# A change to a kernel

A Trainium2 kernel in raw Bass. Each change is traced through the code before it is run; then its result is given, and at the end why.

## The inputs

From the reference program:

~~~python
kernel_name = 'mk_macaron_d1_jaxref_r8_828cc2'
~~~

The reference program's inputs, by name, type and shape:

~~~text
L0_attn_x: float32 [2, 1024, 128]
L0_attn_W_q: float32 [128, 128]
L0_attn_W_k: float32 [128, 128]
L0_attn_W_v: float32 [128, 128]
L0_attn_W_o: float32 [128, 128]
L0_ffn_w_gate: float32 [352, 128]
L0_ffn_w_up: float32 [352, 128]
L0_ffn_w_down: float32 [128, 352]
~~~

## The kernel

This version passes the check below. Parts that the changes do not touch are left out, as marked.

~~~python
from contextlib import ExitStack
import numpy as np
import concourse.bass as bass
from concourse import mybir
ALU = mybir.AluOpType
ACT = mybir.ActivationFunctionType
AX = mybir.AxisListType
F32 = mybir.dt.float32
BF16 = mybir.dt.bfloat16
U32 = mybir.dt.uint32
I32 = mybir.dt.int32
P = 128
B, L, D = 2, 1024, 128
NT = L // P
H, DH = 16, 8
F = 352
QB = 16
G = 4
NG = H // G
FP = 88
FJ = 2 * F // FP
FK = [128, 128, F - 256]
# ... lines 23 to 29 stand in the diff
KS = KR + 3
VG = G * DH
VB = NG * NT * VG
# ... lines 33 to 38 left out
class Chain:
    def __init__(self, engine, sem):
        self.engine, self.sem, self.before, self.n = engine, sem, 0, 0
        engine.sem_clear(sem)
    def wait(self, lane=0):
        if self.n:
            self.engine.wait_ge(self.sem, self.before + lane + 1)
    def step(self, lanes, op):
        for k, lane in enumerate(lanes):
            self.wait(k)
            op(lane).then_inc(self.sem, 1)
        self.before, self.n = self.n, self.n + len(lanes)
def program(nc, x, wgu, wd, wqkv, wo, rope, ident, ident16, ones16, out):
    ctx = ExitStack()
    with ctx:
        def sb(name, shape, dt=F32):
            return ctx.enter_context(nc.sbuf_tensor(name, shape, dt))
        def sem(name):
            return ctx.enter_context(nc.semaphore(name))
        parts_dram = nc.dram_tensor("parts_dram", [2, B * H * HR, L], BF16, kind="Internal").ap()
        shift_dram = nc.dram_tensor("shift_dram", [3, B * H, L], BF16, kind="Internal").ap()
        X = sb("X", [P, (B * NT + 3) * D])
# ... lines 61 to 67 left out
        id32 = sb("id32", [P, P])
        id16 = sb("id16", [P, P], BF16)
        minus_half = sb("minus_half", [P, 1])
        eps = sb("eps", [P, 1])
        wt0 = sb("wt0", [P, FJ * D])
        wt1 = sb("wt1", [P, FJ * D])
        wscale = sb("wscale", [P, 2, 64])
        stats = sb("stats", [P, NS, 6])
        moments = sb("moments", [P, NS, 2])
# ... lines 77 to 82 stand in the diff
        th = sb("th", [P, NS, F])
        hq = sb("hq", [P, NS, F])
        hT = sb("hT", [P, NS, 3, D])
        qk_cos = sb("qk_cos", [P, NS, 2 * D])
        qk_sin = sb("qk_sin", [P, NS, 2 * D])
        rest = sb("rest", [P, NS, 2 * D])
        parts = sb("parts", [P, NS, 2 * H, 3, DH], BF16)
# ... lines 90 to 95 left out
        V = sb("V", [P, B * VB])
# ... lines 97 to 102 left out
        A = sb("A", [P, B * NT * D])
# ... lines 104 to 107 left out
        row_max16 = sb("row_max16", [P, 3, NT], BF16)
        ps = [ctx.enter_context(nc.psum_tensor(f"ps{i}", [P, 2, 512], F32)) for i in range(4)]
        x_loaded, w_loaded, const_loaded = sem("x_loaded"), sem("w_loaded"), sem("const_loaded")
# ... lines 111 to 116 stand in the diff
        th_ready, hq_ready, hT_psum, hT_ready, y_ready = sem("th_ready"), sem("hq_ready"), sem("hT_psum"), sem("hT_ready"), sem("y_ready")
        x_updated = sem("x_updated")
        moments2_ready, rstd2_ready = sem("moments2_ready"), sem("rstd2_ready")
        xn2_ready, xn2T_psum, xn2T_ready, qkv_ready = sem("xn2_ready"), sem("xn2T_psum"), sem("xn2T_ready"), sem("qkv_ready")
        qk_ready, v_copied, split_chain, parts_ready = sem("qk_ready"), sem("v_copied"), sem("split_chain"), sem("parts_ready")
        partsT_psum, partsT_ready, parts_stored = sem("partsT_psum"), sem("partsT_ready"), sem("parts_stored")
        ops_loaded, vop_ready = [sem("ops_loaded0"), sem("ops_loaded1")], sem("vop_ready")
        scores_ready, probs_ready, pv_done = sem("scores_ready"), sem("probs_ready"), sem("pv_done")
        o_copied, oT_psum, o_chain, attn_ready = sem("o_copied"), sem("oT_psum"), sem("o_chain"), sem("attn_ready")
        aT_psum, aT_ready, ao_ready = sem("aT_psum"), sem("aT_ready"), sem("ao_ready")
        out_stored = sem("out_stored")
        zeros_ready, rstd2_chain, staged = sem("zeros_ready"), sem("rstd2_chain"), sem("staged")
        squares_ready, norms_ready = sem("squares_ready"), sem("norms_ready")
        norm_max_ready, norm_maxT_psum, norm_top_ready = sem("norm_max_ready"), sem("norm_maxT_psum"), sem("norm_top_ready")
        choice_ready = sem("choice_ready")
        head_loaded = [sem(f"head_loaded{b}") for b in range(B)]
        head_scores = [sem(f"head_scores{b}") for b in range(B)]
        head_maxima = [sem(f"head_maxima{b}") for b in range(B)]
        head_split, head_stored = [sem(f"head_split{b}") for b in range(B)], [sem(f"head_stored{b}") for b in range(B)]
        head_chain = sem("head_chain")
        block = ctx.enter_context(nc.Block())
        def tile(at):
# ... lines 139 to 151 stand in the diff
                                                        ALU.bitwise_and, ALU.bitwise_or))
            chain.step(lanes, lambda a: v.tensor_scalar(a[5], a[5], 1.5, 2.0 ** 22, ALU.max, ALU.mult))
            chain.step(lanes, lambda a: v.scalar_tensor_tensor(out=a[4], in0=a[4], scalar=PRED, in1=a[5],
                                                               op0=ALU.mult, op1=ALU.add))
# ... lines 156 to 180 stand in the diff
        def a_copy(e, f, s, bank):
            e.wait_ge(xqT_psum, f + 1)
            copy_on(e, xT[:, s, :], bank[:, 0:P]).then_inc(xqT_ready, 1)
        def a_gate(pe, f, s, bank):
            pe.wait_ge(xqT_ready, f + 1)
            pe.matmul(bank[:, 0:F], xT[:, s, :], wguT[:, 0:F], start=True, stop=True).then_inc(g_ready, 1)
        def a_up(pe, f, s, bank):
            pe.matmul(bank[:, 0:F], xT[:, s, :], wguT[:, F:2 * F], start=True, stop=True).then_inc(u_ready, 1)
# ... lines 189 to 206 stand in the diff
                last = pe.transpose(bank[0:kk, k * P:(k + 1) * P], hq[:, s, k * P:k * P + kk], id32[:, :])
            last.then_inc(hT_psum, 1)
        def b_copy(e, f, s, bank):
            e.wait_ge(hT_psum, f + 1)
            copy_on(e, hT[:, s, 0:2, :], bank[:, 0:2 * P].rearrange("p (k n) -> p k n", k=2)).then_inc(hT_ready, 1)
            copy_on(e, hT[0:FK[2], s, 2, :], bank[0:FK[2], 2 * P:3 * P]).then_inc(hT_ready, 1)
        def b_down(pe, f, s, bank):
            pe.wait_ge(hT_ready, 2 * f + 2)
            for k, kk in enumerate(FK):
                last = pe.matmul(bank[:, 0:D], hT[0:kk, s, k, :], wdT[0:kk, k, :], start=(k == 0), stop=(k == 2))
            last.then_inc(y_ready, 1)
        def b_residual(v, at, f, bank):
            v.wait_ge(y_ready, f + 1)
            return v.scalar_tensor_tensor(out=X[:, tile(at)], in0=bank[:, 0:D], scalar=0.25, in1=X[:, tile(at)],
                                          op0=ALU.mult, op1=ALU.add)
# ... lines 222 to 235 stand in the diff
        def c_project(pe, f, s, bank):
            pe.wait_ge(xn2T_ready, f + 1)
            pe.matmul(bank[:, 0:3 * D], xT2[:, s, :], wqkv_sb[:, :], start=True, stop=True).then_inc(qkv_ready, 1)
        def d_rope(v, b, t, f, s, bank):
            c = Chain(v, d_chain)
# ... lines 241 to 251 left out
            dst = V[:, bass.ds(b * VB, VB)].rearrange("p (g c) -> p g c", g=NG)[:, :, bass.ds(t * VG, VG)]
            v.tensor_copy(dst, bank[:, 2 * D:3 * D].rearrange("p (g c) -> p g c", g=NG)).then_inc(v_copied, 1)
            v.wait_ge(d_chain, 3)
            v.tensor_tensor(qk_cos[:, s, :], qk_cos[:, s, :], qk_sin[:, s, :], ALU.add).then_inc(qk_ready, 1)
        def d_norms(v, i, f, s):
            v.wait_ge(squares_ready, f + 1)
            v.tensor_reduce(norms[:, bass.ds(i, 1), :].rearrange("p a h -> p (a h)"),
                            qk_sin[:, s, :].rearrange("p (h d) -> p h d", d=DH), AX.X, ALU.add).then_inc(norms_ready, 1)
# ... lines 260 to 272 stand in the diff
            c.wait()
            g.tensor_copy(part(2), wide(rest)).then_inc(parts_ready, 1)
            g.wait_ge(norms_ready, f + 1)
            g.tensor_tensor(shift16[:, s, :], norms[:, bass.ds(i, 1), 0:H].rearrange("p a h -> p (a h)"),
                            minus_half[:, 0:1].to_broadcast([P, H]), ALU.mult).then_inc(parts_ready, 1)
        def d_transpose(pe, f, s, bank):
            pe.wait_ge(parts_ready, 2 * f + 2)
            dst = bank.bitcast(BF16)
            rows = parts[:, s, :, :, :].rearrange("p h k d -> p (h k d)")
            for k in range(2 * RT):
                pe.transpose(dst[:, k * P:(k + 1) * P], rows[:, k * P:(k + 1) * P], id16[:, :])
            pe.transpose(dst[0:H, 2 * RT * P:(2 * RT + 1) * P], shift16[:, s, :], id16[:, :]).then_inc(partsT_psum, 1)
        def d_copy(a, i, f, bank):
            a.wait_ge(partsT_psum, f + 1)
            src = bank.bitcast(BF16)
            a.copy(partsT[:, bass.ds(i, 1), :, :].rearrange("p o k n -> p (o k) n"),
                   src[:, 0:2 * RT * P].rearrange("p (k n) -> p k n", n=P)).then_inc(partsT_ready, 1)
            a.copy(shiftT[:, bass.ds(i, 1), :].rearrange("p o n -> p (o n)"),
                   src[0:H, 2 * RT * P:(2 * RT + 1) * P]).then_inc(partsT_ready, 1)
        def d_store(sp, b, t, i):
            sp.wait_ge(partsT_ready, 2 * i + 2)
            cols = bass.ds(t * P, P)
            src = partsT[:, bass.ds(i, 1), :, :].rearrange("p o k n -> p (o k) n")
            for qk in range(2):
                dst = parts_dram[qk, bass.ds(b * (H * HR), H * HR), cols].rearrange("(k p) n -> p k n", p=P)
                sp.dma_start(dst, src[:, qk * RT:(qk + 1) * RT, :]).then_inc(parts_stored, 16)
            dst = shift_dram[0, bass.ds(b * H, H), cols]
            sp.dma_start(dst, shiftT[:, bass.ds(i, 1), :].rearrange("p o n -> p (o n)")).then_inc(parts_stored, 16)
        def w_stage(g, i, s):
            g.tensor_copy(A_stage[:, s, :], A[:, tile(i)]).then_inc(staged, 1)
        def w_transpose(pe, i, s, bank):
            pe.wait_ge(staged, i + 1)
            pe.transpose(bank[:, 0:P], A_stage[:, s, :], id32[:, :]).then_inc(aT_psum, 1)
        def w_copy(a, i, s, bank):
            a.wait_ge(aT_psum, i + 1)
            a.copy(xT2[:, s, :], bank[:, 0:P]).then_inc(aT_ready, 1)
        def w_project(pe, i, s, bank):
            pe.wait_ge(aT_ready, i + 1)
            pe.matmul(bank[:, 0:D], xT2[:, s, :], wo_sb[:, :], start=True, stop=True).then_inc(ao_ready, 1)
        def w_residual(v, at, i, s, bank):
# ... lines 313 to 327 stand in the diff
        misc = ps[3]
        @block.sync
        def _(sp):
            for b in range(B):
                sp.dma_start(X[:, (1 + b * NT) * D:(1 + (b + 1) * NT) * D],
                             x[b].rearrange("(p t) d -> p (t d)", t=NT)).then_inc(x_loaded, 16)
            sp.dma_start(wgu_sb[:, :].rearrange("p (j k) -> p j k", j=FJ),
                         wgu.rearrange("(j p) k -> p j k", p=FP)).then_inc(w_loaded, 16)
            sp.dma_start(wd_sb[:, :], wd).then_inc(w_loaded, 16)
            sp.wait_ge(zeros_ready, 1)
            for k in range(1, 3):
# ... lines 339 to 347 stand in the diff
                    return view.rearrange("(h r) n -> r h n", r=HR)[r0:r0 + count]
                for j in range(3):
# ... lines 350 to 353 left out
                sp.dma_start(Qop[par][KR:KS, :, :], shift_dram[:, bass.ds(n * G, G), :]).then_inc(ops_loaded[par], 16)
# ... lines 355 to 369 left out
            for b in range(B):
# ... lines 371 to 394 left out
                if b == 1:
                    sp.wait_ge(x_updated, NT)
                    dst = out[0].rearrange("(p t) d -> p (t d)", t=NT)
                    sp.dma_start(dst[:, 0:(NT - 1) * D], X[:, D:NT * D]).then_inc(out_stored, 16)
# ... lines 399 to 409 stand in the diff
        @block.gpsimd
        def _(g):
            g.memset(zeros16[:, :], 0.0).then_inc(zeros_ready, 1)
            g.memset(minus_half[:, :], -0.5).then_inc(consts_set, 1)
            g.memset(eps[:, :], EPS).then_inc(consts_set, 1)
            g.memset(X[:, 0:D], 0.0).then_inc(consts_set, 1)
            g.memset(X[:, (B * NT + 1) * D:(B * NT + 3) * D], 0.0).then_inc(consts_set, 1)
            for par in range(2):
# ... lines 418 to 439 stand in the diff
                g.tensor_copy(Vop[par][:, :, :, 0:DH], src).then_inc(vop_ready, 1)
            g.wait_ge(v_copied, NT)
            with g.Fori(0, 2) as m:
                for k in range(PER_LOOP):
                    if k % 2 == 0:
                        group_v(m * 2 + k // 2, k // 2)
                    U = m * PER_LOOP + k
# ... lines 447 to 450 left out
            g.wait_ge(v_copied, B * NT)
            g.wait_ge(attn_ready, ATTN_FREE + UNITS)
            with g.Fori(0, 2) as m:
                for k in range(PER_LOOP):
                    if k % 2 == 0:
                        group_v(m * 2 + (NG + k // 2), k // 2)
                    U = m * PER_LOOP + k
# ... lines 458 to 501 stand in the diff
                                ALU.max).then_inc(norm_max_ready, 1)
                v.wait_ge(norm_maxT_psum, b + 1)
                v.tensor_reduce(norm_top[:, b:b + 1], misc[0:1, 1, 0:P], AX.X, ALU.max).then_inc(norm_top_ready, 1)
# ... lines 505 to 537 left out
            with v.Fori(0, 2) as m:
                for k in range(PER_LOOP):
                    U = m * PER_LOOP + k
                    c_apply(v, U + (NT + 1), U + NT, k % 2)
                    if k:
                        copy_o(U - 1, (k - 1) % 2)
                    c_copy(v, U + NT, k % 2, misc[:, 1, :])
                    a_copy(v, U + (NT + 1), (k + 1) % 2, misc[:, 0, :])
# ... lines 546 to 553 stand in the diff
                    c_normalise(v, U + (NT + 2), U + (NT + 1), (k + 1) % 2, misc[:, 1, :])
                copy_o(m * PER_LOOP + (PER_LOOP - 1), 1)
                divide(0, 0, m * 2 + 1, m * PER_LOOP + (PER_LOOP - 1), 1)
            choose_shift(1)
            a_copy(v, B * NT + 1, 1, misc[:, 0, :])
            with v.Fori(0, 2) as m:
                for k in range(PER_LOOP):
                    U = m * PER_LOOP + k
# ... lines 562 to 589 stand in the diff
            a.dma_start(wqkv_sb[:, :], wqkv).then_inc(const_loaded, 16)
            a.dma_start(rope_sb[:, :], rope).then_inc(const_loaded, 16)
# ... lines 592 to 594 left out
            for h in range(2):
                a.copy(wguT[:, h * F:(h + 1) * F], ps[0][:, h, 0:F]).then_inc(wT_copied, 1)
# ... lines 597 to 614 stand in the diff
                if pr == 0:
                    a.wait_ge(pv_done, n0 * (2 * NT) + (k * NT + st + 1))
# ... lines 617 to 619 left out
            with a.Fori(0, 2) as m:
                for k in range(PER_LOOP):
                    U = m * PER_LOOP + k
# ... lines 623 to 629 left out
            with a.Fori(0, 2) as m:
                for k in range(PER_LOOP):
                    U = m * PER_LOOP + k
                    for st in range(NT):
                        exps(m * 2 + NG, k, st, 0)
                        if st == 0:
                            b_tanh(a, U + (B * NT + 1), (k + 1) % 2, misc[:, 0, :])
                        if st == 2:
                            w_copy(a, U, k % 2, misc[:, 1, :])
# ... lines 639 to 656 stand in the diff
            pe.wait_ge(wq_ready, 1)
            for j in range(FJ):
                last = pe.transpose(ps[0][:, j // 4, (j % 4) * FP:(j % 4 + 1) * FP], wgu_sb[:, j * D:(j + 1) * D],
                                    id32[0:FP, 0:FP])
            last.then_inc(wT_psum, 1)
            pe.wait_ge(wq_ready, 2)
            for k, kk in enumerate(FK):
# ... lines 664 to 688 stand in the diff
                pe.wait_ge(choice_ready, b + 1)
                with pe.If(pe.value_load(by_maximum[0:1, b:b + 1]) > 0):
                    with pe.Fori(0, H) as h:
                        pe.wait_ge(head_loaded[b], h * (16 * 12) + 16 * 12)
                        for t in range(NT):
                            if t >= 2:
                                pe.wait_ge(head_maxima[b], h * NT + (t - 1))
                            for q in range(2):
                                last = pe.matmul(ps[t % 2][:, q, :], Qop[0][0:KR, 0, t * P:(t + 1) * P],
# ... lines 698 to 774 left out
            with pe.Fori(0, 2) as m:
                def after(k, st):
# ... lines 777 to 786 left out
                    if st == 6:
                        pe.wait_ge(moments_ready, f + 2)
                        b_down(pe, f, sf, b1)
                        a_transpose(pe, f + 1, si, b0)
                    if st == 7:
                        a_gate(pe, f + 1, si, b0)
# ... lines 793 to 815 stand in the diff
    bf16 = mybir.dt.np(BF16)
    halves = np.arange(D).reshape(H, DH // 2, 2).transpose(0, 2, 1).reshape(-1)
# ... lines 818 to 840 left out
~~~

## The check

Each version is built for the chip and then run in the instruction-level simulator with its race detector on. The run must end, and the outputs must be finite and agree with the reference within bounds. A version can fail by a data race, a semaphore race, a deadlock, NaN or inf, wrong values, a read of memory that it has not written, or a refusal by the build. The simulator fills memory that was never written with NaN and refuses most reads of bytes that still belong to an earlier tile.

## Change 1, to the kernel above

~~~diff
--- before.py
+++ after.py
@@ -23,7 +23,7 @@
 QT = 4
 QC = QT * P
 SLOTS = 2
-NS = 4
+NS = 2
 KR = 9 * DH
 HR = 3 * DH
 RT = H * HR // P
@@ -77,6 +77,12 @@
         rstd = sb("rstd", [P, NS, 2])
         bscale = sb("bscale", [P, NS, 2, 32])
         xn = sb("xn", [P, NS, D])
+        stats2 = sb("stats2", [P, NS, 6])
+        moments2 = sb("moments2", [P, NS, 2])
+        rstd2 = sb("rstd2", [P, NS, 2])
+        xn2 = sb("xn2", [P, NS, D])
+        magic_a = sb("magic_a", [P, NS, D])
+        bscale_a = sb("bscale_a", [P, NS, 2, D // QB])
         magic = sb("magic", [P, NS, F])
         xT = sb("xT", [P, NS, D])
         xT2 = sb("xT2", [P, NS, D])
@@ -111,6 +117,7 @@
         w_chain, wq_ready, wT_psum, wT_copied = sem("w_chain"), sem("wq_ready"), sem("wT_psum"), sem("wT_copied")
         consts_set = sem("consts_set")
         a_chain, b_chain, c_chain, d_chain = sem("a_chain"), sem("b_chain"), sem("c_chain"), sem("d_chain")
+        xn_ready = sem("xn_ready")
         moments_ready, rstd_chain, rstd_ready = sem("moments_ready"), sem("rstd_chain"), sem("rstd_ready")
         xq_ready, xqT_psum, xqT_ready, g_ready = sem("xq_ready"), sem("xqT_psum"), sem("xqT_ready"), sem("g_ready")
         u_ready, gu_used = sem("u_ready"), sem("gu_used")
@@ -139,13 +146,13 @@
             return bass.ds(at * D, D)
         def copy_on(engine, out, in_):
             return engine.copy(out, in_) if engine is nc.scalar else engine.tensor_copy(out, in_)
-        def quantise(v, chain, lanes, n, floor, ready):
+        def quantise(v, chain, lanes):
             def blocks(t):
                 return t.rearrange("p (b k) -> p b k", k=QB)
             def wide(a):
-                return a.unsqueeze(2).to_broadcast([a.shape[0], n // QB, QB])
+                return a.unsqueeze(2).to_broadcast([a.shape[0], a.shape[1], QB])
             chain.step(lanes, lambda a: v.tensor_reduce(a[2], blocks(a[0]), AX.X, ALU.max, apply_absolute_value=True))
-            chain.step(lanes, lambda a: v.tensor_scalar(a[2], a[2], 1.0 / 6.0, floor, ALU.mult, ALU.max))
+            chain.step(lanes, lambda a: v.tensor_scalar(a[2], a[2], 1.0 / 6.0, a[6], ALU.mult, ALU.max))
             chain.step(lanes, lambda a: v.reciprocal(a[3], a[2]))
             chain.step(lanes, lambda a: v.tensor_tensor(blocks(a[4]), blocks(a[0]), wide(a[3]), ALU.mult))
             chain.step(lanes, lambda a: v.tensor_scalar(a[5].bitcast(U32), a[4].bitcast(U32), EXP_BITS, HALF_BIT,
@@ -156,25 +163,33 @@
             chain.step(lanes, lambda a: v.tensor_tensor(a[4], a[4], a[5], ALU.subtract))
             for k, a in enumerate(lanes):
                 chain.wait(k)
-                v.tensor_tensor(blocks(a[1]), blocks(a[4]), wide(a[2]), ALU.mult).then_inc(ready, 1)
-        def stats_of(v, chain, at, s, ready):
-            chain.step([0], lambda _: v.bn_stats(stats[:, s, :], X[:, tile(at)]))
-            chain.wait()
-            v.bn_aggr(moments[:, s, :], stats[:, s, :]).then_inc(ready, 1)
+                v.tensor_tensor(blocks(a[1]), blocks(a[4]), wide(a[2]), ALU.mult).then_inc(a[7], 1)
         def a_stats(v, at, s):
-            stats_of(v, Chain(v, a_chain), at, s, moments_ready)
-        def a_quantise(v, tiles):
             c = Chain(v, a_chain)
-            v.wait_ge(rstd_ready, tiles[-1][1] + 1)
-            c.step(tiles, lambda t: v.tensor_scalar(xn[:, t[2], :], X[:, tile(t[0])], moments[:, t[2], 0:1],
-                                                    rstd[:, t[2], 1:2], ALU.subtract, ALU.mult))
-            quantise(v, c, [(xn[:, s, :], xn[:, s, :], bscale[:, s, 0, 0:D // QB], bscale[:, s, 1, 0:D // QB],
-                             xn[:, s, :], magic[:, s, 0:D]) for _, _, s in tiles], D, 1e-12, xq_ready)
-        def pool_rstd(g, f, s, stats_ready, chain, ready):
+            c.step([0], lambda _: v.bn_stats(stats[:, s, :], X[:, tile(at)]))
+            c.wait()
+            v.bn_aggr(moments[:, s, :], stats[:, s, :]).then_inc(moments_ready, 1)
+        def a_lane(s):
+            return (xn[:, s, :], xn[:, s, :], bscale_a[:, s, 0, :], bscale_a[:, s, 1, :], xn[:, s, :], magic_a[:, s, :],
+                    1e-12, xq_ready)
+        def b_lane(s):
+            n = F // QB
+            return (th[:, s, :], hq[:, s, :], bscale[:, s, 0, 0:n], bscale[:, s, 1, 0:n], th[:, s, :], magic[:, s, :],
+                    2e-12, hq_ready)
+        def a_normalise(v, at, f, s):
+            v.wait_ge(rstd_ready, f + 1)
+            v.tensor_scalar(xn[:, s, :], X[:, tile(at)], moments[:, s, 0:1], rstd[:, s, 1:2],
+                            ALU.subtract, ALU.mult).then_inc(xn_ready, 1)
+        def a_quantise(v, at, f, s):
+            c = Chain(v, a_chain)
+            a_normalise(v, at, f, s)
+            v.wait_ge(xn_ready, f + 1)
+            quantise(v, c, [a_lane(s)])
+        def pool_rstd(g, f, s, m, r, stats_ready, chain, ready):
             g.wait_ge(stats_ready, f + 1)
-            g.tensor_tensor(rstd[:, s, 0:1], moments[:, s, 1:2], eps[:, :], ALU.add).then_inc(chain, 1)
+            g.tensor_tensor(r[:, s, 0:1], m[:, s, 1:2], eps[:, :], ALU.add).then_inc(chain, 1)
             g.wait_ge(chain, f + 1)
-            g.tensor_tensor(rstd[:, s, 1:2], rstd[:, s, 0:1], minus_half[:, :], ALU.pow).then_inc(ready, 1)
+            g.tensor_tensor(r[:, s, 1:2], r[:, s, 0:1], minus_half[:, :], ALU.pow).then_inc(ready, 1)
         def a_transpose(pe, f, s, bank):
             pe.wait_ge(xq_ready, f + 1)
             pe.transpose(bank[:, 0:P], xn[:, s, :], id32[:, :]).then_inc(xqT_psum, 1)
@@ -189,18 +204,27 @@
         def b_tanh(a, f, s, bank):
             a.wait_ge(g_ready, f + 1)
             a.activation(th[:, s, :], bank[:, 0:F], ACT.Tanh, scale=0.5).then_inc(th_ready, 1)
-        def b_hidden(v, tiles):
-            c = Chain(v, b_chain)
-            v.wait_ge(th_ready, tiles[-1][0] + 1)
-            v.wait_ge(u_ready, tiles[-1][0] + 1)
-            c.step(tiles, lambda t: v.scalar_tensor_tensor(out=th[:, t[1], :], in0=th[:, t[1], :], scalar=1.0,
-                                                           in1=t[2][:, 0, 0:F], op0=ALU.add, op1=ALU.mult))
-            for k, (f, s, banks) in enumerate(tiles):
-                c.wait(k)
-                v.tensor_tensor(th[:, s, :], th[:, s, :], banks[:, 1, 0:F], ALU.mult).then_inc(gu_used, 1)
-            v.wait_ge(gu_used, tiles[-1][0] + 1)
-            quantise(v, c, [(th[:, s, :], hq[:, s, :], bscale[:, s, 0, 0:F // QB], bscale[:, s, 1, 0:F // QB],
-                             th[:, s, :], magic[:, s, :]) for _, s, _ in tiles], F, 2e-12, hq_ready)
+        def b_products(v, c, f, s, banks):
+            v.wait_ge(th_ready, f + 1)
+            c.step([0], lambda _: v.scalar_tensor_tensor(out=th[:, s, :], in0=th[:, s, :], scalar=1.0,
+                                                         in1=banks[:, 0, 0:F], op0=ALU.add, op1=ALU.mult))
+            v.wait_ge(u_ready, f + 1)
+            c.wait()
+            v.tensor_tensor(th[:, s, :], th[:, s, :], banks[:, 1, 0:F], ALU.mult).then_inc(gu_used, 1)
+        def b_hidden(v, f, s, banks):
+            b_products(v, Chain(v, b_chain), f, s, banks)
+            c = Chain(v, a_chain)
+            v.wait_ge(gu_used, f + 1)
+            quantise(v, c, [b_lane(s)])
+        def b_hidden_a_quantise(v, f, s, banks, at2, f2, s2, between=None):
+            b_products(v, Chain(v, b_chain), f, s, banks)
+            a_normalise(v, at2, f2, s2)
+            if between:
+                between()
+            c = Chain(v, a_chain)
+            v.wait_ge(gu_used, f + 1)
+            v.wait_ge(xn_ready, f2 + 1)
+            quantise(v, c, [b_lane(s), a_lane(s2)])
         def b_transpose(pe, f, s, bank):
             pe.wait_ge(hq_ready, f + 1)
             for k, kk in enumerate(FK):
@@ -222,14 +246,16 @@
         def c_normalise(v, at, f, s, bank):
             c = Chain(v, c_chain)
             c.step([0], lambda _: b_residual(v, at, f, bank))
-            stats_of(v, c, at, s, moments2_ready)
+            c.step([0], lambda _: v.bn_stats(stats2[:, s, :], X[:, tile(at)]))
+            c.wait()
+            v.bn_aggr(moments2[:, s, :], stats2[:, s, :]).then_inc(moments2_ready, 1)
         def c_apply(v, at, f, s):
             v.wait_ge(rstd2_ready, f + 1)
-            v.tensor_scalar(xn[:, s, :], X[:, tile(at)], moments[:, s, 0:1], rstd[:, s, 1:2],
+            v.tensor_scalar(xn2[:, s, :], X[:, tile(at)], moments2[:, s, 0:1], rstd2[:, s, 1:2],
                             ALU.subtract, ALU.mult).then_inc(xn2_ready, 1)
         def c_transpose(pe, f, s, bank):
             pe.wait_ge(xn2_ready, f + 1)
-            pe.transpose(bank[:, 0:P], xn[:, s, :], id32[:, :]).then_inc(xn2T_psum, 1)
+            pe.transpose(bank[:, 0:P], xn2[:, s, :], id32[:, :]).then_inc(xn2T_psum, 1)
         def c_copy(e, f, s, bank):
             e.wait_ge(xn2T_psum, f + 1)
             copy_on(e, xT2[:, s, :], bank[:, 0:P]).then_inc(xn2T_ready, 1)
@@ -260,13 +286,15 @@
         def d_squares(g, f, s):
             g.wait_ge(qk_ready, f + 1)
             g.tensor_tensor(qk_sin[:, s, :], qk_cos[:, s, :], qk_cos[:, s, :], ALU.mult).then_inc(squares_ready, 1)
-        def d_split(g, i, f, s):
-            c = Chain(g, split_chain)
+        def d_split(g, i, f, s, between=None):
             def part(k):
                 return parts[:, s, :, k, :]
             def wide(t):
                 return t[:, s, :].rearrange("p (h d) -> p h d", d=DH)
+            c = Chain(g, split_chain)
             c.step([0], lambda _: g.tensor_copy(part(0), wide(qk_cos)))
+            if between:
+                between()
             c.step([0], lambda _: g.tensor_tensor(wide(rest), wide(qk_cos), part(0), ALU.subtract))
             c.step([0], lambda _: g.tensor_copy(part(1), wide(rest)))
             c.step([0], lambda _: g.tensor_tensor(wide(rest), wide(rest), part(1), ALU.subtract))
@@ -313,15 +341,16 @@
             c = Chain(v, a_chain)
             v.wait_ge(ao_ready, i + 1)
             c.step([0], lambda _: v.tensor_tensor(X[:, tile(at)], X[:, tile(at)], bank[:, 0:D], ALU.add))
-            stats_of(v, c, at, s, moments_ready)
-        def pair(p):
-            return 2 * p, 2 * p + 1
-        def skewed(stages):
-            for step in range(NS // 2 + len(stages) - 1):
-                for lag, stage in enumerate(stages):
-                    if 0 <= step - lag < NS // 2:
-                        stage(step - lag)
-        ROUNDS = NT // NS
+            c.step([0], lambda _: v.bn_stats(stats[:, s, :], X[:, tile(at)]))
+            c.wait()
+            v.bn_aggr(moments[:, s, :], stats[:, s, :]).then_inc(moments_ready, 1)
+        def over_tiles(engine, step, first, last):
+            for t in range(first, 2):
+                step(t, t % 2)
+            with engine.Fori(0, last // 2 - 1) as r:
+                for k in range(2):
+                    step(r * 2 + (2 + k), k)
+        LAST_F = B * NT + NT + 2
         ATTN_FREE = 2
         UNITS = 2 * NG
         PER_LOOP = 4
@@ -339,9 +368,8 @@
                 sp.dma_start(shift_dram[k], zeros16[:, :]).then_inc(parts_stored, 16)
             for par in range(2):
                 sp.dma_start(Kop[par][KR:KS, :, :], ones16).then_inc(ops_loaded[par], 16)
-            with sp.Fori(0, ROUNDS) as r:
-                for s in range(NS):
-                    d_store(sp, 0, r * NS + s, r * NS + s)
+            with sp.Fori(0, NT) as t:
+                d_store(sp, 0, t, t)
             def load_group(n, par):
                 def rows(qk, r0, count):
                     view = parts_dram[qk, bass.ds(n * (G * HR), G * HR), :]
@@ -399,11 +427,9 @@
                     sp.wait_ge(x_updated, NT + 1)
                     sp.dma_start(dst[:, (NT - 1) * D:NT * D], X[:, NT * D:(NT + 1) * D]).then_inc(out_stored, 16)
             dst = out[1].rearrange("(p t) d -> p (t d)", t=NT)
-            with sp.Fori(0, ROUNDS) as r:
-                for s in range(NS):
-                    t = r * NS + s
-                    sp.wait_ge(x_updated, t + (NT + 2))
-                    sp.dma_start(dst[:, bass.ds(t * D, D)], X[:, tile(t + (NT + 1))]).then_inc(out_stored, 16)
+            with sp.Fori(0, NT) as t:
+                sp.wait_ge(x_updated, t + (NT + 2))
+                sp.dma_start(dst[:, bass.ds(t * D, D)], X[:, tile(t + (NT + 1))]).then_inc(out_stored, 16)
             sp.wait_ge(out_stored, 16 * (NT + 2))
             for par in range(2):
                 sp.wait_ge(ops_loaded[par], 16 + 16 * 13 * 3 * B)
@@ -418,22 +444,21 @@
                 g.memset(Vop[par][:, :, :, :], 1.0).then_inc(consts_set, 1)
             g.wait_ge(consts_set, 6)
             def rstd_1(f, s):
-                pool_rstd(g, f, s, moments_ready, rstd_chain, rstd_ready)
+                pool_rstd(g, f, s, moments, rstd, moments_ready, rstd_chain, rstd_ready)
             def rstd_2(f, s):
-                pool_rstd(g, f, s, moments2_ready, rstd2_chain, rstd2_ready)
-            with g.Fori(0, ROUNDS) as r:
-                base = r * NS
-                skewed([
-                    lambda p: [rstd_1(base + s, s) for s in pair(p)],
-                    lambda p: None,
-                    lambda p: None,
-                    lambda p: [rstd_2(base + s, s) for s in pair(p)],
-                    lambda p: None,
-                    lambda p: [d_squares(g, base + s, s) for s in pair(p)] + [d_split(g, base + s, base + s, s) for s in pair(p)],
-                ])
-            rstd_1(NT, 0)
-            rstd_2(NT, 0)
-            rstd_1(NT + 1, 1)
+                pool_rstd(g, f, s, moments2, rstd2, moments2_ready, rstd2_chain, rstd2_ready)
+            rstd_1(0, 0)
+            rstd_1(1, 1)
+            rstd_1(2, 0)
+            rstd_2(0, 0)
+            rstd_1(3, 1)
+            def tile_step(t, k):
+                d_squares(g, t - 2, k)
+                d_split(g, t - 2, t - 2, k, between=lambda: (rstd_2(t - 1, 1 - k), rstd_1(t + 2, k)))
+            over_tiles(g, tile_step, 2, NT)
+            for t in range(NT - 2, NT):
+                d_squares(g, t, t % 2)
+                d_split(g, t, t, t % 2, between=lambda: rstd_2(t + 1, (t + 1) % 2))
             def group_v(n, par):
                 g.wait_ge(pv_done, n * (2 * NT) + SLOTS)
                 src = V[:, bass.ds(n * (NT * VG), NT * VG)].rearrange("p (t h d) -> p t h d", t=NT, h=G)
@@ -458,44 +483,52 @@
                     w_stage(g, U, k % 2)
                     rstd_1(U + (B * NT + 2), k % 2)
             g.wait_ge(attn_ready, ATTN_FREE + 2 * UNITS)
-            with g.Fori(0, ROUNDS) as r:
-                base = r * NS
-                skewed([
-                    lambda p: [w_stage(g, base + (NT + s), s) for s in pair(p)],
-                    lambda p: [rstd_1(base + (B * NT + NT + 2 + s), s) for s in pair(p)],
-                ])
+            for j in range(3):
+                w_stage(g, NT + j, j % 2)
+                rstd_1(LAST_F + j, j % 2)
+            def last_step(t, k):
+                w_stage(g, t + (NT + 3), (k + 1) % 2)
+                rstd_1(t + (LAST_F + 3), (k + 1) % 2)
+            over_tiles(g, last_step, 0, NT - 4)
+            last_step(NT - 4, 0)
         @block.vector
         def _(v):
             wc = Chain(v, w_chain)
             v.wait_ge(w_loaded, 32)
             quantise(v, wc, [(wgu_sb[:, :], wgu_sb[:, :], wscale[0:FP, 0, :], wscale[0:FP, 1, :], wt0[0:FP, :],
-                              wt1[0:FP, :])], FJ * D, 1e-12, wq_ready)
+                              wt1[0:FP, :], 1e-12, wq_ready)])
             v.wait_ge(wq_ready, 1)
             wc = Chain(v, w_chain)
             quantise(v, wc, [(wd_sb[:, :], wd_sb[:, :], wscale[:, 0, 0:F // QB], wscale[:, 1, 0:F // QB],
-                              wt0[:, 0:F], wt1[:, 0:F])], F, 1e-12, wq_ready)
+                              wt0[:, 0:F], wt1[:, 0:F], 1e-12, wq_ready)])
             v.wait_ge(x_loaded, 16 * B)
             v.wait_ge(const_loaded, 16 * 5)
-            with v.Fori(0, ROUNDS) as r:
-                base = r * NS
-                skewed([
-                    lambda p: [a_stats(v, base + (1 + s), s) for s in pair(p)],
-                    lambda p: a_quantise(v, [(base + (1 + s), base + s, s) for s in pair(p)]),
-                    lambda p: b_hidden(v, [(base + s, s, ps[s]) for s in pair(p)]),
-                    lambda p: [c_normalise(v, base + (1 + s), base + s, s, ps[s][:, 1, :]) for s in pair(p)],
-                    lambda p: [c_apply(v, base + (1 + s), base + s, s) for s in pair(p)],
-                    lambda p: [d_rope(v, 0, base + s, base + s, s, ps[s][:, 1, :]) for s in pair(p)],
-                    lambda p: [d_norms(v, base + s, base + s, s) for s in pair(p)],
-                ])
-            v.wait_ge(consts_set, 6)
-            a_stats(v, NT + 1, 0)
-            a_quantise(v, [(NT + 1, NT, 0)])
-            a_copy(v, NT, 0, misc[:, 0, :])
-            b_hidden(v, [(NT, 0, misc)])
-            b_copy(v, NT, 0, misc[:, 0, :])
-            c_normalise(v, NT + 1, NT, 0, misc[:, 1, :])
-            a_stats(v, NT + 2, 1)
-            a_quantise(v, [(NT + 2, NT + 1, 1)])
+            for t in range(2):
+                a_stats(v, 1 + t, t)
+            for t in range(2):
+                a_normalise(v, 1 + t, t, t)
+            c = Chain(v, a_chain)
+            v.wait_ge(xn_ready, 2)
+            quantise(v, c, [a_lane(0), a_lane(1)])
+            def tile_step(t, k, first=False):
+                a_stats(v, t + 3, k)
+                b_hidden_a_quantise(v, t, k, ps[k], t + 3, t + 2, k,
+                                    between=None if first else lambda: c_apply(v, t, t - 1, 1 - k))
+                if not first:
+                    d_rope(v, 0, t - 1, t - 1, 1 - k, ps[2 + (1 - k)][:, 1, :])
+                c_normalise(v, t + 1, t, k, ps[k][:, 1, :])
+                if not first:
+                    d_norms(v, t - 1, t - 1, 1 - k)
+            tile_step(0, 0, first=True)
+            over_tiles(v, tile_step, 1, NT)
+            b_products(v, Chain(v, b_chain), NT, 0, ps[0])
+            c_apply(v, NT, NT - 1, 1)
+            c = Chain(v, a_chain)
+            v.wait_ge(gu_used, NT + 1)
+            quantise(v, c, [b_lane(0)])
+            d_rope(v, 0, NT - 1, NT - 1, 1, ps[3][:, 1, :])
+            d_norms(v, NT - 1, NT - 1, 1)
+            c_normalise(v, NT + 1, NT, 0, ps[0][:, 1, :])
             def choose_shift(b):
                 v.wait_ge(norms_ready, (b + 1) * NT)
                 v.tensor_reduce(norm_max[:, b:b + 1], norms[:, b * NT:(b + 1) * NT, :], AX.XY,
@@ -546,8 +579,7 @@
                     d_rope(v, 1, U, U + NT, k % 2, misc[:, 1, :])
                     a_stats(v, U + (NT + 3), k % 2)
                     d_norms(v, U + NT, U + NT, k % 2)
-                    a_quantise(v, [(U + (NT + 3), U + (NT + 2), k % 2)])
-                    b_hidden(v, [(U + (NT + 1), (k + 1) % 2, misc)])
+                    b_hidden_a_quantise(v, U + (NT + 1), (k + 1) % 2, misc, U + (NT + 3), U + (NT + 2), k % 2)
                     if k:
                         divide(0, 0, m * 2 + (k - 1) // 2, U - 1, (k - 1) % 2)
                     b_copy(v, U + (NT + 1), (k + 1) % 2, misc[:, 0, :])
@@ -562,28 +594,37 @@
                     u = U + UNITS
                     if k:
                         copy_o(u - 1, (k - 1) % 2)
-                    b_hidden(v, [(U + (B * NT + 1), (k + 1) % 2, misc)])
+                    b_hidden(v, U + (B * NT + 1), (k + 1) % 2, misc)
                     w_residual(v, U + 1, U, k % 2, misc[:, 1, :])
                     if k:
                         divide(1, 0, m * 2 + (k - 1) // 2, u - 1, (k - 1) % 2)
-                    a_quantise(v, [(U + 1, U + (B * NT + 2), k % 2)])
+                    a_quantise(v, U + 1, U + (B * NT + 2), k % 2)
                     a_copy(v, U + (B * NT + 2), k % 2, misc[:, 0, :])
                     b_residual(v, U, U + (B * NT + 1), misc[:, 1, :]).then_inc(x_updated, 1)
                 copy_o(m * PER_LOOP + (UNITS + PER_LOOP - 1), 1)
                 divide(1, 0, m * 2 + 1, m * PER_LOOP + (UNITS + PER_LOOP - 1), 1)
-            f = B * NT + 1 + NT
-            b_hidden(v, [(f, 1, misc)])
-            b_residual(v, NT, f, misc[:, 1, :]).then_inc(x_updated, 1)
-            with v.Fori(0, ROUNDS) as r:
-                base = r * NS
-                f0 = base + (B * NT + NT + 2)
-                at = base + (NT + 1)
-                skewed([
-                    lambda p: [w_residual(v, at + s, base + (NT + s), s, ps[s][:, 1, :]) for s in pair(p)],
-                    lambda p: a_quantise(v, [(at + s, f0 + s, s) for s in pair(p)]),
-                    lambda p: b_hidden(v, [(f0 + s, s, ps[s]) for s in pair(p)]),
-                    lambda p: [b_residual(v, at + s, f0 + s, ps[s][:, 1, :]).then_inc(x_updated, 1) for s in pair(p)],
-                ])
+            b_hidden(v, LAST_F - 1, 1, misc)
+            w_residual(v, NT + 1, NT, 0, ps[2][:, 1, :])
+            w_residual(v, NT + 2, NT + 1, 1, ps[3][:, 1, :])
+            b_residual(v, NT, LAST_F - 1, misc[:, 1, :]).then_inc(x_updated, 1)
+            for t in range(2):
+                a_normalise(v, NT + 1 + t, LAST_F + t, t)
+            c = Chain(v, a_chain)
+            v.wait_ge(xn_ready, LAST_F + 2)
+            quantise(v, c, [a_lane(0), a_lane(1)])
+            def residual(t, k):
+                b_residual(v, t + (NT + 1), t + LAST_F, ps[k][:, 1, :]).then_inc(x_updated, 1)
+            def last_step(t, k, first=False):
+                w_residual(v, t + (NT + 3), t + (NT + 2), k, ps[2 + k][:, 1, :])
+                if not first:
+                    residual(t - 1, 1 - k)
+                b_hidden_a_quantise(v, t + LAST_F, k, ps[k], t + (NT + 3), t + (LAST_F + 2), k)
+            last_step(0, 0, first=True)
+            over_tiles(v, last_step, 1, NT - 2)
+            for t in range(NT - 2, NT):
+                residual(t - 1, (t - 1) % 2)
+                b_hidden(v, t + LAST_F, t % 2, ps[t % 2])
+            residual(NT - 1, 1)
         @block.scalar
         def _(a):
             a.dma_start(id32[:, :], ident).then_inc(const_loaded, 16)
@@ -597,18 +638,23 @@
             a.wait_ge(wT_psum, 2)
             a.copy(wdT[:, 0:2, :], ps[1][:, 0, 0:2 * P].rearrange("p (k n) -> p k n", k=2)).then_inc(wT_copied, 1)
             a.copy(wdT[0:FK[2], 2, :], ps[1][0:FK[2], 0, 2 * P:3 * P]).then_inc(wT_copied, 1)
-            with a.Fori(0, ROUNDS) as r:
-                base = r * NS
-                skewed([
-                    lambda p: [a_copy(a, base + s, s, ps[s][:, 0, :]) for s in pair(p)],
-                    lambda p: [b_tanh(a, base + s, s, ps[s][:, 0, :]) for s in pair(p)],
-                    lambda p: [b_copy(a, base + s, s, ps[s][:, 0, :]) for s in pair(p)],
-                    lambda p: [c_copy(a, base + s, s, ps[s][:, 0, :]) for s in pair(p)],
-                    lambda p: None,
-                    lambda p: None,
-                    lambda p: [d_copy(a, base + s, base + s, ps[s][:, 0, :]) for s in pair(p)],
-                ])
-            b_tanh(a, NT, 0, misc[:, 0, :])
+            a_copy(a, 0, 0, ps[0][:, 0, :])
+            b_tanh(a, 0, 0, ps[0][:, 0, :])
+            def tile_step(t, k, first=0):
+                if first < 2:
+                    c_copy(a, t - 1, 1 - k, ps[2 + (1 - k)][:, 0, :])
+                a_copy(a, t + 1, 1 - k, ps[1 - k][:, 0, :])
+                b_tanh(a, t + 1, 1 - k, ps[1 - k][:, 0, :])
+                if not first:
+                    d_copy(a, t - 2, t - 2, ps[2 + k][:, 0, :])
+                b_copy(a, t, k, ps[k][:, 0, :])
+            tile_step(0, 0, first=2)
+            tile_step(1, 1, first=1)
+            over_tiles(a, tile_step, 2, NT)
+            c_copy(a, NT - 1, 1, ps[3][:, 0, :])
+            d_copy(a, NT - 2, NT - 2, ps[2][:, 0, :])
+            b_copy(a, NT, 0, ps[0][:, 0, :])
+            d_copy(a, NT - 1, NT - 1, ps[3][:, 0, :])
             def exps(n0, k, st, pr):
                 kk = (k % 2) * NT + st
                 a.wait_ge(scores_ready, n0 * (4 * NT) + (k * 2 * NT + 2 * st + pr + 1))
@@ -639,18 +685,25 @@
                         if st == 5:
                             b_copy(a, U + (B * NT + 1), (k + 1) % 2, misc[:, 0, :])
                         exps(m * 2 + NG, k, st, 1)
-            f = B * NT + 1 + NT
-            b_tanh(a, f, 1, misc[:, 0, :])
-            b_copy(a, f, 1, misc[:, 0, :])
-            with a.Fori(0, ROUNDS) as r:
-                base = r * NS
-                f0 = base + (B * NT + NT + 2)
-                skewed([
-                    lambda p: [w_copy(a, base + (NT + s), s, ps[s][:, 0, :]) for s in pair(p)],
-                    lambda p: [a_copy(a, f0 + s, s, ps[s][:, 0, :]) for s in pair(p)],
-                    lambda p: [b_tanh(a, f0 + s, s, ps[s][:, 0, :]) for s in pair(p)],
-                    lambda p: [b_copy(a, f0 + s, s, ps[s][:, 0, :]) for s in pair(p)],
-                ])
+            b_tanh(a, LAST_F - 1, 1, misc[:, 0, :])
+            for t in range(2):
+                w_copy(a, NT + t, t, ps[2 + t][:, 0, :])
+            b_copy(a, LAST_F - 1, 1, misc[:, 0, :])
+            a_copy(a, LAST_F, 0, ps[0][:, 0, :])
+            b_tanh(a, LAST_F, 0, ps[0][:, 0, :])
+            w_copy(a, NT + 2, 0, ps[2][:, 0, :])
+            def last_step(t, k):
+                a_copy(a, t + (LAST_F + 1), 1 - k, ps[1 - k][:, 0, :])
+                b_tanh(a, t + (LAST_F + 1), 1 - k, ps[1 - k][:, 0, :])
+                w_copy(a, t + (NT + 3), 1 - k, ps[2 + (1 - k)][:, 0, :])
+                b_copy(a, t + LAST_F, k, ps[k][:, 0, :])
+            over_tiles(a, last_step, 0, NT - 4)
+            last_step(NT - 4, 0)
+            for t in range(NT - 3, NT):
+                if t < NT - 1:
+                    a_copy(a, t + (LAST_F + 1), (t + 1) % 2, ps[(t + 1) % 2][:, 0, :])
+                    b_tanh(a, t + (LAST_F + 1), (t + 1) % 2, ps[(t + 1) % 2][:, 0, :])
+                b_copy(a, t + LAST_F, t % 2, ps[t % 2][:, 0, :])
         @block.tensor
         def _(pe):
             pe.wait_ge(const_loaded, 16 * 5)
@@ -664,25 +717,37 @@
                 last = pe.transpose(ps[1][0:kk, 0, k * P:(k + 1) * P], wd_sb[:, k * P:k * P + kk], id32[:, :])
             last.then_inc(wT_psum, 1)
             pe.wait_ge(wT_copied, 4)
-            with pe.Fori(0, ROUNDS) as r:
-                base = r * NS
-                skewed([
-                    lambda p: [a_transpose(pe, base + s, s, ps[s][:, 0, :]) for s in pair(p)]
-                    + [(a_gate(pe, base + s, s, ps[s][:, 0, :]), a_up(pe, base + s, s, ps[s][:, 1, :])) for s in pair(p)],
-                    lambda p: [b_transpose(pe, base + s, s, ps[s][:, 0, :]) for s in pair(p)],
-                    lambda p: [b_down(pe, base + s, s, ps[s][:, 1, :]) for s in pair(p)],
-                    lambda p: [c_transpose(pe, base + s, s, ps[s][:, 0, :]) for s in pair(p)]
-                    + [c_project(pe, base + s, s, ps[s][:, 1, :]) for s in pair(p)],
-                    lambda p: None,
-                    lambda p: [d_transpose(pe, base + s, s, ps[s][:, 0, :]) for s in pair(p)],
-                ])
-                pe.wait_ge(partsT_ready, 2 * (base + NS))
-                pe.wait_ge(v_copied, base + NS)
-            a_transpose(pe, NT, 0, misc[:, 0, :])
-            a_gate(pe, NT, 0, misc[:, 0, :])
-            a_up(pe, NT, 0, misc[:, 1, :])
-            b_transpose(pe, NT, 0, misc[:, 0, :])
-            b_down(pe, NT, 0, misc[:, 1, :])
+            a_transpose(pe, 0, 0, ps[0][:, 0, :])
+            a_gate(pe, 0, 0, ps[0][:, 0, :])
+            a_up(pe, 0, 0, ps[0][:, 1, :])
+            def tile_step(t, k, first=0):
+                ab, ab1, cd, cd1 = ps[k], ps[1 - k], ps[2 + k], ps[2 + (1 - k)]
+                if first < 2:
+                    c_transpose(pe, t - 1, 1 - k, cd1[:, 0, :])
+                a_transpose(pe, t + 1, 1 - k, ab1[:, 0, :])
+                if first < 2:
+                    c_project(pe, t - 1, 1 - k, cd1[:, 1, :])
+                a_gate(pe, t + 1, 1 - k, ab1[:, 0, :])
+                if first < 2:
+                    pe.wait_ge(moments2_ready, t)
+                a_up(pe, t + 1, 1 - k, ab1[:, 1, :])
+                if not first:
+                    d_transpose(pe, t - 2, k, cd[:, 0, :])
+                    pe.wait_ge(partsT_ready, 2 * t - 2)
+                    pe.wait_ge(v_copied, t - 1)
+                b_transpose(pe, t, k, ab[:, 0, :])
+                b_down(pe, t, k, ab[:, 1, :])
+            tile_step(0, 0, first=2)
+            tile_step(1, 1, first=1)
+            over_tiles(pe, tile_step, 2, NT)
+            c_transpose(pe, NT - 1, 1, ps[3][:, 0, :])
+            c_project(pe, NT - 1, 1, ps[3][:, 1, :])
+            d_transpose(pe, NT - 2, 0, ps[2][:, 0, :])
+            b_transpose(pe, NT, 0, ps[0][:, 0, :])
+            b_down(pe, NT, 0, ps[0][:, 1, :])
+            d_transpose(pe, NT - 1, 1, ps[3][:, 0, :])
+            pe.wait_ge(partsT_ready, 2 * NT)
+            pe.wait_ge(v_copied, NT)
             def choose_shift(b):
                 pe.wait_ge(norm_max_ready, b + 1)
                 pe.transpose(misc[0:1, 1, 0:P], norm_max[:, b:b + 1], id32[:, :]).then_inc(norm_maxT_psum, 1)
@@ -793,23 +858,39 @@
                         pe.wait_ge(x_updated, i + 1)
                         a_up(pe, f + 1, si, b1)
                 attend(1, m, after)
-            f = B * NT + 1 + NT
-            b_transpose(pe, f, 1, misc[:, 0, :])
-            b_down(pe, f, 1, misc[:, 1, :])
             pe.wait_ge(attn_ready, ATTN_FREE + 2 * UNITS)
+            w_transpose(pe, NT, 0, ps[2][:, 0, :])
+            w_project(pe, NT, 0, ps[2][:, 1, :])
+            b_transpose(pe, LAST_F - 1, 1, misc[:, 0, :])
+            b_down(pe, LAST_F - 1, 1, misc[:, 1, :])
             pe.wait_ge(x_updated, NT + 1)
-            with pe.Fori(0, ROUNDS) as r:
-                base = r * NS
-                f0 = base + (B * NT + NT + 2)
-                skewed([
-                    lambda p: [w_transpose(pe, base + (NT + s), s, ps[s][:, 0, :]) for s in pair(p)]
-                    + [w_project(pe, base + (NT + s), s, ps[s][:, 1, :]) for s in pair(p)],
-                    lambda p: [a_transpose(pe, f0 + s, s, ps[s][:, 0, :]) for s in pair(p)]
-                    + [(a_gate(pe, f0 + s, s, ps[s][:, 0, :]), a_up(pe, f0 + s, s, ps[s][:, 1, :])) for s in pair(p)],
-                    lambda p: [b_transpose(pe, f0 + s, s, ps[s][:, 0, :]) for s in pair(p)],
-                    lambda p: [b_down(pe, f0 + s, s, ps[s][:, 1, :]) for s in pair(p)],
-                ])
-                pe.wait_ge(x_updated, base + (NT + 1 + NS))
+            w_transpose(pe, NT + 1, 1, ps[3][:, 0, :])
+            w_project(pe, NT + 1, 1, ps[3][:, 1, :])
+            a_transpose(pe, LAST_F, 0, ps[0][:, 0, :])
+            a_gate(pe, LAST_F, 0, ps[0][:, 0, :])
+            a_up(pe, LAST_F, 0, ps[0][:, 1, :])
+            w_transpose(pe, NT + 2, 0, ps[2][:, 0, :])
+            w_project(pe, NT + 2, 0, ps[2][:, 1, :])
+            def gate_up(t, k, first=False):
+                a_transpose(pe, t + LAST_F, k, ps[k][:, 0, :])
+                a_gate(pe, t + LAST_F, k, ps[k][:, 0, :])
+                if not first:
+                    pe.wait_ge(x_updated, t + NT)
+                a_up(pe, t + LAST_F, k, ps[k][:, 1, :])
+            def down(t, k):
+                b_transpose(pe, t + LAST_F, k, ps[k][:, 0, :])
+                b_down(pe, t + LAST_F, k, ps[k][:, 1, :])
+            def last_step(t, k):
+                gate_up(t + 1, 1 - k)
+                w_transpose(pe, t + (NT + 3), 1 - k, ps[2 + (1 - k)][:, 0, :])
+                w_project(pe, t + (NT + 3), 1 - k, ps[2 + (1 - k)][:, 1, :])
+                down(t, k)
+            over_tiles(pe, last_step, 0, NT - 4)
+            last_step(NT - 4, 0)
+            for t in range(NT - 3, NT):
+                if t < NT - 1:
+                    gate_up(t + 1, (t + 1) % 2)
+                down(t, t % 2)
 def kernel(L0_attn_x, L0_attn_W_q, L0_attn_W_k, L0_attn_W_v, L0_attn_W_o, L0_ffn_w_gate, L0_ffn_w_up, L0_ffn_w_down):
     import concourse.bacc as bacc
     from concourse.bass_utils import run_bass_kernel_spmd
~~~

### Trace

1. Hunks in order.
- NS goes from 4 to 2, and stats2, moments2, rstd2, xn2, magic_a and bscale_a are added. xn_ready is new.
- `quantise` takes its floor and ready semaphore from the lane tuple. a_lane, b_lane, a_normalise, b_products and b_hidden_a_quantise are new, and pool_rstd takes its buffers.
- c_normalise, c_apply and c_transpose move to the "2" buffers. d_split gains `between`. over_tiles replaces skewed.
- Sync loops become plain `Fori(0, NT)`.
- GpSimd, Vector, Scalar and Tensor get new batch-0 loops (a/b in ps[0], ps[1]; c/d in ps[2], ps[3]) and new final-batch loops. The lone `v.wait_ge(consts_set, 6)` goes.
- Prologues and tails around LAST_F = 16+8+2 = 26 are rewritten on all four engines.

2. Lane shapes. `wide` now uses `a.shape[1]`: 64 for wscale (8·128/16), 22 for b_lane, 8 for a_lane, which equal the old n // QB. magic and magic_a are distinct, so the two interleaved lanes share no scratch. This closes.

3. Does the removed consts_set wait leave X's memset tiles 17 and 18 unordered? GpSimd runs `g.wait_ge(consts_set, 6)` before its first rstd_1, and Vector waits rstd_ready in a_normalise before any read of tile 17. The order is carried through rstd_ready.

4. Counts for xn_ready, rstd_ready and moments_ready. The prologue gives f=0,1. tile_step(0..7) gives f=2..9. The batch-1 loop gives 10..17 and the second loop 18..25. The end starts at 26, matching `v.wait_ge(xn_ready, LAST_F + 2)`. GpSimd's rstd_1 runs 0..3, then t+2 = 4..9. rstd_2 runs 0, then 1..6, then 7 and 8. Each f is met once, in order.

5. Batch-0 progress, t=0, 1, 2. Vector step 0 needs th_ready 1 and rstd_ready 3. Tensor has done gate and up for 0, and GpSimd reaches rstd_1(2) from moments_ready 3. Step 1 needs rstd_ready 4, behind rstd_2(0), fed by c_normalise(0). In step 2 GpSimd does d_squares(0) (qk_ready 1 from step 1), then rstd_2(1) and rstd_1(4), fed by step 1's c_normalise(1) and by the a_stats that opens Vector's step 2. Tensor's d_transpose(0) needs parts_ready 2, supplied after d_norms(0). No cycle shows here.

6. Reuse of ps[0] bank 1 by a_up(2): `pe.wait_ge(moments2_ready, t)` with t=1 means c_normalise(0) has read it, since bn_aggr waits on the residual through c_chain. For ps[2], d_transpose(0) is followed by waits for partsT_ready 2 and v_copied 1 before c_transpose(2) and c_project(2). These are semaphore-ordered, so no bank is shared at once.

7. Does NS=2 overwrite qk_cos[0] in d_rope(2) while d_split(0) reads it after `between`? d_rope(2) follows a_normalise(5), which waits rstd_ready 6, from rstd_1(5) inside d_split(1). GpSimd has by then waited on the d_split(0) chain. Closed. parts[0] is rewritten by d_split(2) only after qk_ready 3, which follows y_ready 3, which follows Tensor's partsT_ready wait.

8. Batch-0 tail. Tensor: c(7), d_transpose(6), b(8), d_transpose(7). Scalar: c_copy(7), d_copy(6), b_copy(8), d_copy(7). d_split(7) needs rstd_2(8), fed by c_normalise(8) from b_down(8), which Tensor issues before d_transpose(7). It drains.

9. Start of the last batch: do the four orders agree? Tensor, after the attention loop:
`w_transpose(pe, NT, 0, ...)`, `w_project(pe, NT, 0, ...)`, `b_transpose(pe, LAST_F - 1, 1, ...)`, `b_down(pe, LAST_F - 1, 1, ...)`, `pe.wait_ge(x_updated, NT + 1)`, and only then `w_transpose(pe, NT + 1, 1, ...)`.
Scalar: `b_tanh(a, LAST_F - 1, ...)`, then `for t in range(2): w_copy(a, NT + t, ...)`, then `b_copy(a, LAST_F - 1, ...)`.

10. Values. The second loop handles i=0..7, leaving aT_psum at 8. w_transpose(8) makes it 9 and w_copy(8) passes. w_copy(9) begins with `a.wait_ge(aT_psum, i + 1)`, that is 10. The only increment of aT_psum is in w_transpose, so 10 needs w_transpose(9). Tensor first has to pass b_down(25), whose wait is hT_ready ≥ 2·25+2 = 52. The loop's copies end at f=24 with 50, so 51 and 52 come only from b_copy(25). That copy stands behind w_copy(9) in Scalar's stream. The Trainium skill's architecture page says each engine has its own instruction stream and synchronises with the others only through semaphores. Its PSUM page calls the ScalarE queue strict FIFO, so b_copy(25) cannot go ahead of the blocked copy.

11. Could Vector supply the missing value? Its order is b_hidden(25), w_residual(i=8), w_residual(i=9), then b_residual(25) with x_updated. b_hidden(25) can complete, giving hq_ready 26, and b_transpose(25) can run. w_residual(9) waits ao_ready 10, from w_project(9), behind Tensor's `pe.wait_ge(x_updated, NT + 1)` = 9. x_updated is 8 after the loop's U=0..7, and the ninth increment is b_residual(25), behind w_residual(9). That is a second closed cycle, between Vector and Tensor. Neither depends on timing.

12. Could GpSimd release either? It does w_stage(8), rstd_1(26) after moments_ready 27 from w_residual(8), then w_stage(9). That makes staged 10, which w_transpose(9) would need, but Tensor never reaches it. GpSimd then stops at rstd_1(27), needing moments_ready 28 from w_residual(9). Nothing it does touches aT_psum, hT_ready or x_updated.

13. Steady loop of the last batch, briefly. last_step(0) on Tensor does gate_up(1), w(11), down(0). Scalar does a_copy(27), b_tanh(27), w_copy(11), b_copy(26), the same order. The disagreement is confined to the prologue.

14. Weighing. The batch-0 rewrite closes at every place tried. Some batch-1 lines are left out, but the hT_ready and x_updated increments of the second batch are in the printed helpers and loops, and those of aT_psum and ao_ready are in the printed helpers, whose calls in Tensor's second loop are left out. The prologue's two cycles are certain on every schedule and stop the run before the last outputs are stored. The forecast is a hang: Scalar on aT_psum ≥ 10, Tensor on hT_ready ≥ 52, Vector on ao_ready ≥ 10.

Verdict before the run: it deadlocks (chance of passing: 3 in 100).

### Result

The version deadlocked.

~~~text
DeadlockException: Deadlock detected!
simulate(): machine quiescent with 46 timeline(s) still parked — deadlock:
  core 0 I-1130: parked on SemWait { wait: SyncWait { sync_type: semaphore, id: 113, ant_name: Some("moments_ready"), wait_mode: sem_ge_imm, wait_value: Some(28), wait_reg: None }, receive_overhead_ns: 35 }
  core 0 I-2767: parked on SemWait { wait: SyncWait { sync_type: semaphore, id: 153, ant_name: Some("ao_ready"), wait_mode: sem_ge_imm, wait_value: Some(10), wait_reg: None }, receive_overhead_ns: 7 }
[cut]
~~~

## Trying a fix

Steps 9 to 11 found this fault. The message's `ao_ready` ≥ 10 is step 11's `w_residual` of tile 9, and `moments_ready` ≥ 28 is step 12's `rstd_1(27)`; the rest is cut. Scalar and Vector must both put f=25 before tile 9, because `misc` is `ps[3]`.

~~~diff
--- before.py
+++ after.py
@@ -606,6 +606,6 @@
             b_hidden(v, LAST_F - 1, 1, misc)
             w_residual(v, NT + 1, NT, 0, ps[2][:, 1, :])
+            b_residual(v, NT, LAST_F - 1, misc[:, 1, :]).then_inc(x_updated, 1)
             w_residual(v, NT + 2, NT + 1, 1, ps[3][:, 1, :])
-            b_residual(v, NT, LAST_F - 1, misc[:, 1, :]).then_inc(x_updated, 1)
             for t in range(2):
                 a_normalise(v, NT + 1 + t, LAST_F + t, t)
@@ -687,7 +687,7 @@
                         exps(m * 2 + NG, k, st, 1)
             b_tanh(a, LAST_F - 1, 1, misc[:, 0, :])
-            for t in range(2):
-                w_copy(a, NT + t, t, ps[2 + t][:, 0, :])
+            w_copy(a, NT, 0, ps[2][:, 0, :])
             b_copy(a, LAST_F - 1, 1, misc[:, 0, :])
+            w_copy(a, NT + 1, 1, ps[3][:, 0, :])
             a_copy(a, LAST_F, 0, ps[0][:, 0, :])
             b_tanh(a, LAST_F, 0, ps[0][:, 0, :])
~~~

Scalar now gives `hT_ready` 52 before it asks for `aT_psum` 10, and Vector gives `x_updated` 9 before it asks for `ao_ready` 10, so Tensor can reach tile 9. Counts and buffers stay the same, and `ps[3]` is reused only after f=25 has been read. From there `last_step` agrees on all four engines down to f=33. The risk left is a race in the final batch, which the deadlock kept from running, or a wrong value. Chance of passing: 88 in 100.

The patched version passed the check.

The run confirms that the patched version ends without a race and with correct outputs; it was not run on a chip. The patch cures the fault. It gives up only an issue order that could never complete, and no other printed place needs mending. Neither hunk was run alone. The cause's "must both put f=25 before tile 9" holds for Tensor's printed order; with added waits, Tensor could instead have been moved.

## Why change 1 failed

The rule is that engines meeting only through semaphores must not each hold, behind a blocked wait, the step that the other's wait needs. It comes from the code's order and from the skill pages on separate instruction streams and strict FIFO queues.

Before the change, Scalar's `b_copy` and Vector's `b_residual` of f = 25 stood ahead of the final batch's `w_copy` and `w_residual` calls, in agreement with Tensor. A chip would hang too, though no chip run shows it.

The trace in hindsight. Steps 9 to 11 decided it, and they hold. Step 12 foretold where GpSimd stops and step 14 where Vector stops; the message prints both waits. The second cycle in step 11 is real by the code, and the patched version removes it by moving `b_residual` ahead of the second `w_residual`. The patched version keeps the batch-0 rewrite and the steady loop, so its pass settles in the simulator the doubts closed in steps 3 to 8 and 13. Steps 6 and 7 rested partly on left-out lines of `d_rope`, and step 10's count of 8 partly on Tensor's left-out calls of `w_transpose` in the second loop, which the printed `w_copy` calls fit.

To carry over. When a software pipeline is re-interleaved by hand, in its prologue or elsewhere, write each engine's order side by side and check that no engine waits for a later tile before issuing the step of an earlier tile that the producer of that later tile is waiting for, directly or through another engine.
